# A change to a kernel

A Trainium2 kernel in raw Bass. Each change is traced through the code before it is run; then its result is given, and at the end why.

## The inputs

From the reference program:

~~~python
kernel_name = 'mk_sandwich_d1_jaxref_r4_da72ca'
_drawn_inputs = setup_inputs
def setup_inputs(seed: int=0):
    np.random.seed(seed)
    _w = jnp.asarray
    def _L0_attn_setup():
        import jax, jax.numpy as jnp
        import numpy as np
        DIM = 256
        DIM_HEAD = 64
        HEADS = DIM // DIM_HEAD
        B, N = (2, 512)
        LN_EPS = 1e-05
        RMS_EPS = 1e-08
        def _rmsnorm(x, gamma):
            d = x.shape[-1]
            norm = jnp.linalg.norm(x, axis=-1, keepdims=True) * d ** (-0.5)
            return x / jnp.maximum(norm, RMS_EPS) * gamma
        def _layernorm(x, gamma, beta):
            mu = jnp.mean(x, axis=-1, keepdims=True)
            var = jnp.var(x, axis=-1, keepdims=True)
            return (x - mu) * jax.lax.rsqrt(var + LN_EPS) * gamma + beta
        key = jax.random.key(seed)
        ks = jax.random.split(key, 8)
        s = DIM ** (-0.5)
        return {'x': jax.random.normal(ks[0], (B, N, DIM), dtype=jnp.float32), 'ln_gamma': jnp.ones((DIM,), jnp.float32), 'ln_beta': jnp.zeros((DIM,), jnp.float32), 'q_gamma': jnp.ones((DIM_HEAD,), jnp.float32), 'k_gamma': jnp.ones((DIM_HEAD,), jnp.float32), 'w_q': jax.random.normal(ks[1], (DIM, DIM), jnp.float32) * s, 'w_k': jax.random.normal(ks[2], (DIM, DIM), jnp.float32) * s, 'w_v': jax.random.normal(ks[3], (DIM, DIM), jnp.float32) * s, 'w_o': jax.random.normal(ks[4], (DIM, DIM), jnp.float32) * s, 'b_o': jnp.zeros((DIM,), jnp.float32)}
    _L0_attn_in = _L0_attn_setup()
    def _L0_ffn_setup():
        import jax, jax.numpy as jnp
        import numpy as np
        B, S, H, E = (2, 2048, 256, 8)
        SCALE = 0.5
        key = jax.random.key(seed)
        k1, k2 = jax.random.split(key)
        x = jax.random.normal(k1, (B, S, H), dtype=jnp.float32)
        gate_w = jax.random.normal(k2, (E, H), dtype=jnp.float32) * 0.02
        coeff = SCALE * (1.0 + 0.05 * jnp.arange(E, dtype=jnp.float32))
        expert_w = coeff[:, None, None] * jnp.eye(H, dtype=jnp.float32)
        return {'x': x, 'gate_w': gate_w, 'expert_w': expert_w}
    _L0_ffn_in = _L0_ffn_setup()
    _d = {'L0_attn_x': _L0_attn_in['x'], 'L0_attn_ln_gamma': _L0_attn_in['ln_gamma'], 'L0_attn_ln_beta': _L0_attn_in['ln_beta'], 'L0_attn_q_gamma': _L0_attn_in['q_gamma'], 'L0_attn_k_gamma': _L0_attn_in['k_gamma'], 'L0_attn_w_q': _L0_attn_in['w_q'], 'L0_attn_w_k': _L0_attn_in['w_k'], 'L0_attn_w_v': _L0_attn_in['w_v'], 'L0_attn_w_o': _L0_attn_in['w_o'], 'L0_attn_b_o': _L0_attn_in['b_o'], 'L0_ffn_gate_w': _L0_ffn_in['gate_w'], 'L0_ffn_expert_w': _L0_ffn_in['expert_w']}
    _x0 = _d['L0_attn_x']
    _d['L0_attn_x'] = jax.random.normal(jax.random.fold_in(jax.random.key(seed), 1), (2, 2048, 256), dtype=_x0.dtype)
    del _x0
    return _d
def setup_inputs(seed=0):
    import zlib
    import numpy as np
    out = dict(_drawn_inputs(seed))
    spreads = {'L0_attn_ln_gamma': (1.0, 0.2),
     'L0_attn_ln_beta': (0.0, 0.1),
     'L0_attn_q_gamma': (1.0, 0.2),
     'L0_attn_k_gamma': (1.0, 0.2),
     'L0_attn_b_o': (0.0, 0.1)}
    factors = {}
    for name, (base, spread) in spreads.items():
        noise = np.random.default_rng([zlib.crc32(name.encode()), seed]).standard_normal(out[name].shape)
        drawn = base * np.exp(spread * noise) if base else spread * noise
        out[name] = jnp.asarray(drawn.astype(out[name].dtype))
    for name, factor in factors.items():
        out[name] = (out[name] * factor).astype(out[name].dtype)
    return out
~~~

## The kernel

This version passes the check below. Parts that the changes do not touch are left out, as marked.

~~~python
import math
from contextlib import ExitStack
import concourse.bass as bass
from concourse import mybir
def build(nc, x, wqkvT, woT, weT, wgT, ln_gamma, ln_beta, q_gamma, k_gamma, b_o, out):
    f32, f32r, u32 = mybir.dt.float32, mybir.dt.float32r, mybir.dt.uint32
    f16, bf16 = mybir.dt.float16, mybir.dt.bfloat16
    ALU, ACT, AX = mybir.AluOpType, mybir.ActivationFunctionType, mybir.AxisListType
    P = 128
    NB, N, D = x.shape
    DH = q_gamma.shape[0]
    H = D // DH
# ... lines 13 to 16 left out
    NG = NT // TG
    QB = 1024
    NQB = N // QB
    QT = QB // P
# ... lines 21 to 33 left out
    NTOK = NB * N
# ... lines 35 to 45 left out
    DG = D + NE
    NP = NT // 2
    MS = NT + 2 * TG
    BY_POOL = (NB - 1) * NP
    with ExitStack() as ctx:
        def sb(name, shape, dt):
            return ctx.enter_context(nc.sbuf_tensor(name, shape, dt))
# ... lines 53 to 96 left out
        at = (NPR - IN_K) * 2 * RW
# ... lines 98 to 123 left out
        eps = sb("eps", [P, 2], f32)
# ... lines 125 to 129 left out
        qmD = sb("qmD", [H, H], f32)
        top, root2, quot = (sb(n, [P, H], f32) for n in ("top", "root2", "quot"))
        nbias = sb("nbias", [P, NQB, H], f32)
        rl = sb("rl", [P, 2, QT], f32)
        e_f2 = e_f32[:, 2 * QB:]
        dump = [e_f32[:, i * D:(i + 1) * D] for i in range(4)]
        def scratch(at, shape, rows=P):
            n = math.prod(shape)
            a = e_f2[0:rows, at:at + n]
            return a.rearrange("p (a b) -> p a b", b=shape[1]) if len(shape) == 2 else a
        MT = 2 * max(gb - ga for _, ga, gb in PASSES)
        gs, prank, pge, prow = (scratch(i * MT * NE, (MT, NE)) for i in range(4))
        pz, pdn, pon, pdd, pup = (scratch(4 * MT * NE + i * NE, (NE,)) for i in range(5))
        prowf = scratch(4 * MT * NE + 5 * NE, (MT,))
        LATE = NSL - 2 * EARLY
        MARKS = (len(PASSES) + 1) * NE
        v32 = v_mm[:, :, :].rearrange("p a c -> p (a c)").bitcast(f32)
        tcmp = v32[0:1, 0:LATE * MARKS].rearrange("p (a b) -> p a b", b=MARKS)
        tnew = v32[0:1, LATE * MARKS:LATE * MARKS + LATE]
        fcmp = sb("fcmp", [1, 2 * EARLY, NE], f32)
        fnew = sb("fnew", [1, 2 * EARLY], f32)
# ... lines 151 to 157 stand in the diff
        absent = e_x[:, :, :].rearrange("p s n -> p (s n)")[:, 0:2 * RW].bitcast(u32)
        zero8 = sb("zero8", [P, NE], f32)
        chunk_id = sb("chunk_id", [1, NSL], f32)
        cnt, chk, old, full = (sb(n, [P, 2, NE], f32) for n in ("cnt", "chk", "old", "full"))
        inc = sb("inc", [P, len(PASSES) + 2, NE], f32)
        rowat = sb("rowat", [P, NB * NT], u32)
        eoff = sb("eoff", [1, NSL], u32)
        usum, usd, urs = (sb(n, [P, 2, 2], f32) for n in ("usum", "usd", "urs"))
        banks = ctx.enter_context(nc.psum_tensor("banks", [P, 8 * BANK], f32))
        def bank(i, n=1):
            return banks[:, i * BANK:(i + n) * BANK]
        ps_S = [bank(2 * i, 2) for i in range(3)]
        ps_O = bank(6, 2).rearrange("p (b c) -> p b c", c=BANK)[:, :, 0:QT // 2 * (DH + 1)].rearrange(
            "p b (q c) -> p b q c", c=DH + 1)
        ps_T = bank(0, 2).rearrange("p (k c) -> p k c", k=KH)
        ps_QK = [bank(2), bank(3)]
        ps_V = [bank(4)[:, 0:D], bank(5)[:, 0:D]]
        ps_VG = [bank(4)[:, 0:DG], bank(5)[:, 0:DG]]
        ps_TQ = bank(6).bitcast(f16)[:, 0:H * P]
        ps_TK = bank(7).bitcast(f16)[:, 0:H * P]
        ps_TQK = bank(6, 2).bitcast(f16).rearrange("p (a c) -> p a c", a=2)[:, :, 0:H * P].rearrange("p a (h n) -> p a h n", h=H)
        ps_Y = [[bank(2 + i % 2 * 2 + t)[:, 0:DG] for t in range(2)] for i in range(NP)]
# ... lines 180 to 191 left out
        ps_gm = bank(5)[:, 0:NE]
        WSLOTS = NT // 2 // KH
        raw_we = x_all[:, 0:KH * WSLOTS, :].rearrange("p (k e) d -> p k e d", k=KH)
        raw_q = q_T[:, :].bitcast(f32)
        raw_wqkv = raw_q[:, 0:KH * 3 * D].rearrange("p (k n) -> p k n", k=KH)
        raw_wo = raw_q[:, KH * 3 * D:KH * 4 * D].rearrange("p (k n) -> p k n", k=KH)
        raw_wg = sb("raw_wg", [P, KH, NE], f32)
        CQ, CESC, CV, CIV = (c_[:, i:i + 1] for i in range(4))
        CESC2 = c_[:, 16:17]
        tmp = [c_[:, i:i + 1] for i in range(4, 16)]
        def sems(names):
            return [sem("s_" + n) for n in names.split()]
        s_x, s_small, s_wq, s_wo, s_we, s_init, s_sc = (sem("s_" + n) for n in "x small wq wo we init sc".split())
        s_rt = [sem(f"s_rt{i}") for i in range(NPR)]
        s_o = [sem(f"s_o{i}") for i in range(NOT)]
        s_wx = [sem(f"s_wx{i}") for i in range(NE // 2)]
        s_cast = [sem(f"s_cast{i}") for i in range(NHI)]
        s_kc = [sem(f"s_kc{i}") for i in range(NG)]
        s_id, s_ones, s_wf, s_qg, s_q2 = sems("id ones wf qg q2")
        s_xr, s_xw, s_tid, s_wI, s_wl2 = sems("xr xw tid wI wl2")
        s_prep, s_const, s_ws, s_woc, s_wgc, s_bc, s_wm, s_b2, s_bq, s_wl = sems("prep const ws woc wgc bc wm b2 bq wl")
# ... lines 213 to 219 stand in the diff
        s_prepA, s_wh, s_bh, s_wt, s_sd, s_yh, s_sq, s_vh, s_nr, s_hi, s_ke, s_mx = sems("prepA wh bh wt sd yh sq vh nr hi ke mx")
        s_E, s_EhA, s_ah, s_y2, s_r1, s_r2, s_xn, s_weh = sems("E EhA ah y2 r1 r2 xn weh")
        s_hh, s_us, s_ur, s_warm, s_baseA = sems("hh us ur warm baseA")
        s_prepP, s_T, s_P, s_T2, s_mxT, s_mxB = sems("prepP T P T2 mxT mxB")
        s_S, s_PV, s_T3, s_Y, s_R, s_TX, s_U, s_WT, s_WG = sems("S PV T3 Y R TX U WT WG")
        x_d = x.rearrange("b (t p) d -> p (b t) d", p=P)
        out_rows = out.rearrange("b n d -> (b n) d")
        rows_d = nc.dram_tensor("rows_d", (NSL * P, RW), f32).ap()
        def spread(ap, axis, n):
            ap = ap.unsqueeze(axis)
            shape = list(ap.shape)
            shape[axis] = n
            return ap.to_broadcast(shape)
        def means(n, count):
            return slice(n % MS, n % MS + count)
        def normal_done(engine, n):
            engine.wait_ge(s_xp, min(n, 2 * BY_POOL))
            if n > 2 * BY_POOL:
                engine.wait_ge(s_xn, n - 2 * BY_POOL)
        def tiles(q):
            return min(2, NPG - 2 * q)
# ... lines 241 to 248 left out
        def groups(body):
            for gi in range(NG):
                body(gi, first=gi == 0, last=gi == NG - 1)
# ... lines 252 to 269 left out
        def _(sp):
# ... lines 271 to 277 left out
            for gi in range(1, NG):
# ... lines 279 to 286 left out
            def turned_keys(b):
                for gi in range(NG):
# ... lines 289 to 301 left out
            for b in range(0, NB):
# ... lines 303 to 308 left out
                for gi in range(NG if b + 1 < NB else 0):
                    g = (b + 1) * NG + gi
                    normal_done(sp, (g - NG + 1) * TG)
# ... lines 312 to 314 left out
            for q in range(NPR):
                if q == 0:
                    sp.wait_ge(s_S, NB * ALL)
                    sp.wait_ge(s_sc, (NB - 1) * NT * 16)
                if q == EARLY:
                    sp.wait_ge(s_sc, NB * NT * 16)
# ... lines 321 to 324 left out
        def _(pool):
# ... lines 326 to 328 left out
            for i, v in enumerate((LN_EPS, LN_EPS ** 2)):
                pool.memset(eps[:, i:i + 1], v).then_inc(s_eps, 1)
# ... lines 331 to 349 left out
            pool.iota(tid[:, :], [[P, NB * NT]], base=0, channel_multiplier=1).then_inc(s_tid, 1)
# ... lines 351 to 368 left out
            def name_tokens(b, gi):
                pool.wait_ge(s_T3, b * NP + min(TG // 2 * (gi + 1) + 1, NP))
                own, n = slice(gi * TG, (gi + 1) * TG), (b * NG + gi) * TG
                pool.tensor_copy(x1_all[:, own, D], mv[:, means(n, TG), 0]).then_inc(s_mean, 1)
                pool.tensor_copy(x1_all[:, own, D + 2].bitcast(u32), tid[:, n:n + TG]).then_inc(s_tid, 1)
            def x1_normal(b, i):
                pr = b * NP + i
                pool.wait_ge(s_k2, pr + 1)
                for t in range(2):
                    n = 2 * pr + t
                    pool.tensor_scalar(x1_all[:, 2 * i + t, 0:D], x_all[:, 2 * i + t, :], mv[:, n % MS, 0:1], r2[:, i % 2, t:t + 1],
                                       ALU.subtract, ALU.mult).then_inc(s_xp, 1)
            def scatter_tile(b, i):
# ... lines 382 to 384 left out
                pool.wait_ge(s_tid, TIDS + b * NG + i // TG + 1)
                pool.wait_ge(s_mean, b * NG + i // TG + 1)
# ... lines 387 to 403 left out
            for b in range(0, NB):
                for gi in range(0, NG):
                    for t in range(TG):
                        n = (b * NG + gi) * TG + t
# ... lines 408 to 435 left out
                for gi in range(NG if b + 1 < NB else 0):
# ... lines 437 to 439 left out
                if b == NB - 1:
# ... lines 441 to 452 left out
        def _(act):
# ... lines 454 to 457 left out
            act.activation(warm[:, :], ones[:, 0:1], ACT.Sqrt).then_inc(s_prepA, 1)
            def prepare():
                act.wait_ge(s_wq, 16)
                act.activation(sq[1].rearrange("p (k d) -> p k d", k=KH), raw_wqkv[:, :, 2 * D:3 * D], ACT.Square,
                               accum_out=part[:, 0:1]).then_inc(s_prepA, 1)
                act.wait_ge(s_small, 128)
                act.activation(sq[0][:, 0:KH], gam[:, :], ACT.Square, accum_out=part[:, 1:2]).then_inc(s_prepA, 1)
                act.activation(sq[0][:, KH:2 * KH], bet[:, :], ACT.Square, accum_out=part[:, 2:3]).then_inc(s_prepA, 1)
                for k in range(KH):
                    act.activation(wqkv_h[:, k, 0:3 * D], raw_wqkv[:, k, :], ACT.Copy, scale=gam[:, k:k + 1]).then_inc(s_wh, 1)
# ... lines 468 to 473 left out
            def output_weight_sums():
                act.wait_ge(s_prep, 6)
                act.activation(tmp[7], tmp[6], ACT.Sqrt).then_inc(s_prepA, 1)
                act.wait_ge(s_wo, 16)
                for k in range(KH):
                    act.activation(sq[1][:, k * D:(k + 1) * D], raw_wo[:, k, :], ACT.Copy, accum_out=wosum[:, k:k + 1]).then_inc(s_woc, 1)
                act.activation(sq[0][0:3, 0:D], bo_row[:, :], ACT.Copy, accum_out=bsum[:, :]).then_inc(s_bc, 1)
# ... lines 481 to 498 left out
            def u_squares(q):
# ... lines 500 to 502 left out
                for t in range(tiles(q)):
                    act.activation(dump[q % 2 * 2 + t], ps_U[q % NU][:, t, :], ACT.Square, accum_out=usum[:, q % 2, t:t + 1]).then_inc(s_us, 1)
            def u_root(q):
# ... lines 506 to 508 left out
                act.activation(usd[:, q % 2, :], usum[:, q % 2, :], ACT.Sqrt, bias=eps[:, 0:1], scale=1.0 / D).then_inc(s_ur, 1)
            def second_base(q):
# ... lines 511 to 513 left out
                act.activation(ot[q % NOT][:, 1, :], rt[q][:, 1, 0:D], ACT.Identity, bias=rt[q][:, 1, D:D + 1],
                               scale=rt[q][:, 1, D + 1:D + 2]).then_inc(s_baseA, 1)
            for b in range(0, NB):
                def root(g):
                    act.wait_ge(s_eps, 2)
                    act.wait_ge(s_dve, g * LN_OPS + 2 * TG)
                    act.activation(sd[:, g % 3, :], mv[:, means(g * TG, TG), 1], ACT.Sqrt, bias=eps[:, 1:2], scale=1.0 + LN_EPS).then_inc(s_sd, 1)
                def high_y(g):
# ... lines 522 to 524 left out
                    if g // NG * NP > 0:
                        act.wait_ge(s_Y, g // NG * NP)
                    act.activation(y_both[g % 2][0][:, :, :], ps_T, ACT.Copy).then_inc(s_yh, 1)
                def squares(n, at, t):
                    act.wait_ge(s_P, n + 1)
                    if n - 1 > 0:
                        act.wait_ge(s_ss, n - 1)
                    if n == 0:
                        act.wait_ge(s_bc, 1)
                    if n == 1:
                        act.wait_ge(s_woc, KH)
                    act.activation(sq[t % 2], ps_QK[t % 2], ACT.Square).then_inc(s_sq, 1)
                    if n == 0:
                        act.wait_ge(s_cv, 2)
                    act.activation(v_mm[:, at * H:(at + 1) * H, 0:DH], ps_V[t % 2].rearrange("p (h d) -> p h d", h=H),
                                   ACT.Copy, scale=CV).then_inc(s_vh, 1)
                    act.activation(x_gate[:, at, :], ps_VG[t % 2][:, D:], ACT.Copy,
                                   scale=sd[:, n // TG % 3, t:t + 1]).then_inc(s_vh, 1)
                def group_normal(g, gi, half):
                    act.wait_ge(s_nf, g - g // NG)
                    act.wait_ge(s_T, g)
                    for t in range(half * TG // 2, (half + 1) * TG // 2):
                        act.activation(xhat[:, t, :], x_all[:, gi * TG + t, :], ACT.Identity, bias=off[:, t:t + 1],
                                       scale=rs[:, t:t + 1]).then_inc(s_xh, 1)
                def high_expert(w):
                    e, k = w // KH, w % KH
                    act.wait_ge(s_wm, 2 * w + 2)
                    act.activation(we_h[:, k, e * D:(e + 1) * D], raw_we[:, k, e % WSLOTS, :], ACT.Identity,
                                   bias=wmean[:, w:w + 1]).then_inc(s_weh, 1)
                def norms(n):
                    act.wait_ge(s_ss, n + 1)
                    act.activation(nr[:, :], ss[:, :], ACT.Sqrt, scale=1.0 / (DH * KSCALE ** 2)).then_inc(s_nr, 1)
                def high_qk(n, t):
                    qn, qs = qk_n[t % 2], qk_s[t % 2]
                    act.wait_ge(s_qg, n + 1)
                    if n - 1 > 0:
                        act.wait_ge(s_T2, n - 1)
                    hi = DH * swapped(n % NT)
                    act.activation(qs[:, :, hi:hi + DH], qn.rearrange("p (h d) -> p h d", d=DH), ACT.Copy).then_inc(s_hi, 1)
                def move_qk(n, at):
                    if n == 0:
                        act.wait_ge(s_wf, 2)
                    act.wait_ge(s_T2, n + 1)
                    a = 1 + swapped(at)
                    act.activation(qk_T[:, 0:a + 1:a, :].rearrange("p a (h n) -> p a h n", h=H)[:, :, :, at * P:(at + 1) * P],
                                   ps_TQK, ACT.Copy).then_inc(s_ke, 1)
                def move_k(n, at):
                    act.wait_ge(s_T2, n + 1)
                    act.activation(k_T[:, swapped(at), :].rearrange("p (h n) -> p h n", h=H)[:, :, at * P:(at + 1) * P],
                                   ps_TK.rearrange("p (h n) -> p h n", h=H), ACT.Copy).then_inc(s_ke, 1)
                def root_of_largest():
                    act.wait_ge(s_mxB, b * NQB + 1)
                    act.activation(top[:, :], ps_mB[0], ACT.Sqrt, scale=4.0).then_inc(s_mx, 1)
                def a_act(gi, first=False, last=False):
# ... lines 579 to 587 stand in the diff
                        if t == 2 and gi + 2 < NG:
                            root(g + 2)
                        if n == 0:
                            transposed_output_weights()
                        if n == 1:
                            gate_of_output()
                        if t == 2 and not last:
                            high_y(g + 1)
                        if not (first and t < 2):
                            move_qk(n - 2, at - 2)
                        if t == 0 and not last and n:
                            if first:
                                group_normal(g + 1, gi + 1, 0)
                            group_normal(g + 1, gi + 1, 1)
                        if t == TG - 1 and gi + 2 < NG:
                            group_normal(g + 2, gi + 2, 0)
                        if t == 1 and last:
                            root_of_largest()
                if b == 0:
                    root(0)
                    prepare()
# ... lines 609 to 611 left out
                    root(1)
                    group_normal(1, 1, 0)
                    group_normal(1, 1, 1)
                groups(a_act)
                end = b * NT + NT
                def exp_step(hh, h, k):
# ... lines 618 to 625 left out
                    act.activation(whole[s % ALL % NEF], ps_S[s % ALL % 3], ACT.Exp, bias=bias_of(h, k // NT), scale=CESC).then_inc(s_E, 1)
# ... lines 627 to 641 left out
                        if h == 0 and k == 1:
                            move_k(end - 1, NT - 1)
                        if expert_at(hh * STEPS + k - 5) is not None:
                            high_expert(expert_at(hh * STEPS + k - 5))
                if 2 * b > 0:
                    act.wait_ge(s_warm, 2 * b)
                act.activation(warm[:, :], ones[:, 0:1], ACT.Exp).then_inc(s_warm, 1)
                head_act(b, 0)
                for h in range(1, H):
                    head_act(b, h)
                def high_attention(i):
                    pr = b * NP + i
                    at = i % 2 * 2 * P
                    act.wait_ge(s_T3, pr + 1)
                    if pr - 3 > 0:
                        act.wait_ge(s_Y, pr - 3)
                    act.activation(y_both[i // 2 % 2][0][:, :, at:at + 2 * P].rearrange("p k (t c) -> p k t c", t=2), ps_T3[i % 2], ACT.Copy).then_inc(s_ah, 1)
                def y_squares(i):
                    pr = b * NP + i
                    if pr - 1 > 0:
                        act.wait_ge(s_r1, pr - 1)
# ... lines 663 to 676 stand in the diff
                        act.wait_ge(s_x1, 2 * pr + t + 1)
                        act.activation(x1_all[:, 2 * i + t, 0:D], x_all[:, 2 * i + t, :], ACT.Square, bias=mv[:, (2 * pr + t) % MS, 0:1],
                                       scale=-1.0, accum_out=x1_all[:, 2 * i + t, D + 1:D + 2]).then_inc(s_b1, 1)
                    act.wait_ge(s_b1, 2 * pr + 2)
                    dev = x1_all[:, 2 * i:2 * i + 2, D + 1]
                    act.activation(dev, dev, ACT.Sqrt, bias=eps[:, 0:1], scale=1.0 / D).then_inc(s_r2, 1)
                def x1_normal(i):
                    pr = b * NP + i
                    act.wait_ge(s_k1x, pr - BY_POOL + 1)
                    for t in range(2):
                        act.activation(x1_all[:, 2 * i + t, 0:D], x_all[:, 2 * i + t, :], ACT.Identity, bias=shift[:, i % 2, t:t + 1],
                                       scale=r2[:, i % 2, t:t + 1]).then_inc(s_xn, 1)
                high_attention(0)
                round_step((b + 1) * ALL - 1)
                high_attention(1)
                act.wait_ge(s_warm, 2 * b + 1)
                act.activation(warm[:, :], ones[:, 0:1], ACT.Sqrt).then_inc(s_warm, 1)
                act.wait_ge(s_S, (b * H + H) * STEPS)
                for i in range(NP):
                    y_squares(i)
                    y_root(i)
                    if i == NP - 2 and b + 1 < NB:
                        root((b + 1) * NG)
                    if i == NP - 1 and b + 1 < NB:
                        high_y((b + 1) * NG)
                    if i + 2 < NP:
                        high_attention(i + 2)
                    if i >= 1:
                        x1_deviation(i - 1)
                    if b * NP + i - 2 >= BY_POOL:
                        x1_normal(i - 2)
                if b + 1 < NB:
                    x1_deviation(NP - 1)
                else:
                    x1_deviation(NP - 1)
                    x1_normal(NP - 2)
                    high_rows(0)
                    high_rows(1)
                    x1_normal(NP - 1)
            for q in range(NPR):
                if 0 < q < NPR - 1 and q + 1 != EARLY:
                    high_rows(q + 1)
                if act_bases(q):
                    second_base(q)
                u_squares(q)
                u_root(q)
                if q + 1 == EARLY:
                    high_rows(EARLY)
        @block.vector
        def _(dve):
# ... lines 727 to 828 left out
            for b in range(0, NB):
                def group_stats(g, gi, half):
                    dve.wait_ge(s_x, g * 16 + 16)
                    for t in range(half * TG // 2, (half + 1) * TG // 2):
                        dve.bn_stats(st[:, t, :], x_all[:, gi * TG + t, :]).then_inc(s_dve, 1)
                def group_aggregates(g):
                    dve.wait_ge(s_dve, g * LN_OPS + TG)
                    for t in range(TG):
                        dve.bn_aggr(mv[:, (g * TG + t) % MS, :], st[:, t, :]).then_inc(s_dve, 1)
                def whole_group_stats(g, gi):
                    group_stats(g, gi, 0)
                    group_stats(g, gi, 1)
                    group_aggregates(g)
                def group_normal(g, gi):
                    dve.wait_ge(s_sd, g + 1)
                    dve.reciprocal(rs[:, :], sd[:, g % 3, :]).then_inc(s_dve, 1)
                    dve.wait_ge(s_dve, g * LN_OPS + 2 * TG + 1)
                    if g > 0:
                        dve.wait_ge(s_T, g)
                    for t in range(TG):
                        dve.tensor_scalar(xhat[:, t, :], x_all[:, gi * TG + t, :],
                                          mv[:, (g * TG + t) % MS, 0:1], rs[:, t:t + 1], ALU.subtract, ALU.mult).then_inc(s_xh, 1)
# ... lines 851 to 884 left out
                    qs = qk_s[t % 2]
                    hi = DH * swapped(at)
                    lo = DH - hi
                    dve.tensor_tensor(qs[:, :, lo:lo + DH], qk_n[t % 2].rearrange("p (h d) -> p h d", d=DH),
                                      qs[:, :, hi:hi + DH], ALU.subtract).then_inc(s_lo, 1)
                    dve.wait_ge(s_q2, n + 1)
                    dve.tensor_reduce(qn2[:, at:at + 1, :].rearrange("p o h -> p (o h)"),
                                      q_sq[:, :].rearrange("p (h d) -> p h d", d=DH), AX.X, ALU.add).then_inc(s_qs, 1)
                def expert_mean(w):
                    e, k = w // KH, w % KH
                    dve.wait_ge(s_wI, w + 1)
                    dve.tensor_reduce(wesum[:, w:w + 1], raw_we[:, k, e % WSLOTS, :], AX.X, ALU.add).then_inc(s_wm, 1)
                    dve.wait_ge(s_wm, 2 * w + 1)
                    dve.tensor_scalar(wmean[:, w:w + 1], wesum[:, w:w + 1], -1.0 / D, None, ALU.mult).then_inc(s_wm, 1)
                def low_expert(w):
                    e, k = w // KH, w % KH
                    cols = slice(e * D, (e + 1) * D)
                    dve.wait_ge(s_weh, w + 1)
                    dve.scalar_tensor_tensor(out=we_l[:, k, cols], in0=raw_we[:, k, e % WSLOTS, :], scalar=wmean[:, w:w + 1],
                                             in1=we_h[:, k, cols].bitcast(f32), op0=ALU.add, op1=ALU.subtract).then_inc(s_wl2, 1)
                def a_dve(gi, first=False, last=False):
# ... lines 906 to 913 stand in the diff
                        if n < 2:
                            normal_qk(n, t)
                        if t < 2 and gi + 2 < NG:
                            group_stats(g + 2, gi + 2, t)
                        if t == 1 and gi + 2 < NG:
                            group_aggregates(g + 2)
                        if n >= 2:
                            normal_qk(n, t)
                        if first and t == 0:
                            for p, (pb, ga, gb) in enumerate(PASSES):
                                if pb == b - 1 and gb == NP:
                                    page(p)
                        if n == 1:
                            gate_of_output()
                        if not (first and t < 1):
                            low_qk(n - 1, at - 1, t - 1)
                        if t == 2 and not last:
                            low_y(g + 1)
                        if t == 2 and gi + 2 < NG:
                            normal_factors(g + 2)
                        if gi == NG - 2 and t == 3:
# ... lines 935 to 937 left out
                        if last and t == 2:
                            bias(0)
# ... lines 940 to 953 left out
                def root_of_largest(qb):
# ... lines 955 to 961 left out
                    dve.tensor_tensor(root2[:, :], root2[:, :], quot[:, :], ALU.add).then_inc(s_rsum, 1)
                def bias(qb):
                    if qb == 0:
                        if b == 0:
                            dve.tensor_scalar(CESC2, tmp[3], -0.5, None, ALU.mult).then_inc(s_rsum, 1)
                            dve.wait_ge(s_rsum, 1)
                        dve.wait_ge(s_mx, b + 1)
                        dve.tensor_scalar(nbias[:, 0, :], top[:, :], CESC2, TOP, ALU.mult, ALU.add).then_inc(s_nb, 1)
                    else:
                        dve.wait_ge(s_rsum, b + 2)
# ... lines 972 to 976 left out
                if b == 0:
                    whole_group_stats(0, 0)
                    group_normal(0, 0)
# ... lines 980 to 982 left out
                    whole_group_stats(1, 1)
# ... lines 984 to 995 left out
                def parts(hh, h, k):
# ... lines 997 to 1006 left out
                    elif dve_casts(s):
                        dve.wait_ge(s_EhD, casts(dve_casts, s))
# ... lines 1009 to 1011 left out
                def round_step(s):
# ... lines 1013 to 1017 left out
                    dve.tensor_copy(high[s % ALL % NHI], whole[s % ALL % NEF]).then_inc(s_EhD, 1)
# ... lines 1019 to 1040 left out
                def low_attention(i):
                    pr = b * NP + i
                    at = i % 2 * 2 * P
                    hi, lo = y_both[i // 2 % 2]
                    dve.wait_ge(s_ah, pr + 1)
                    dve.tensor_tensor(lo[:, :, at:at + 2 * P].rearrange("p k (t c) -> p k t c", t=2), ps_T3[i % 2],
                                      hi[:, :, at:at + 2 * P].rearrange("p k (t c) -> p k t c", t=2).bitcast(f32), ALU.subtract).then_inc(s_al, 1)
                def head_dve(b, h):
                    hh = b * H + h
                    for k in range(STEPS):
                        if k % NT == OUT and k >= NT:
                            move_out(h, k // NT - 1)
                        if k == OUT and h:
                            move_out(h - 1, NQB - 1)
                        if h == H - 1 and k == STEPS - 2:
                            low_attention(0)
                        if expert_at(hh * STEPS + k + 1) is not None:
                            expert_mean(expert_at(hh * STEPS + k + 1))
                        if expert_at(hh * STEPS + k - 5) is not None:
                            low_expert(expert_at(hh * STEPS + k - 5))
                        parts(hh, h, k)
                        if h == 0 and k == 0:
                            round_step(b * ALL + FIRST_BY_DVE)
                            largest_out(1)
                        if h == 0 and k == 4:
                            root_of_largest(1)
                            bias(1)
                        if b == NB - 1 and h == 1 and k == NT // 2:
                            first_pages()
# ... lines 1070 to 1075 stand in the diff
                    dve.reciprocal(rs1[:, i % 2, :], sd1[:, i % 2, :]).then_inc(s_k1, 1)
                    dve.wait_ge(s_k1, pr + 1)
                def residual(i):
                    pr = b * NP + i
                    if pr == 0:
                        dve.wait_ge(s_xw, KH * WSLOTS * 16)
                    if 2 * i == XT:
                        dve.wait_ge(s_xr, (b + 1) * (NEF - 4) * 16)
                    for t in range(2):
                        dve.scalar_tensor_tensor(out=x_all[:, 2 * i + t, :], in0=ps_Y[i][t][:, 0:D],
                                                 scalar=rs1[:, i % 2, t:t + 1], in1=x_all[:, 2 * i + t, :], op0=ALU.mult, op1=ALU.add).then_inc(s_x1, 1)
                def gate_scores(i):
                    at = 2 * (i - max(ga for pb, ga, gb in PASSES if pb == b and ga <= i))
                    for t in range(2):
                        dve.scalar_tensor_tensor(out=gs[:, at + t, :], in0=ps_Y[i][t][:, D:], scalar=rs1[:, i % 2, t:t + 1],
                                                 in1=x_gate[:, 2 * i + t, :], op0=ALU.mult, op1=ALU.add).then_inc(s_gs, 1)
                def x1_factors(i):
                    pr = b * NP + i
                    dve.wait_ge(s_r2, pr + 1)
                    if 2 * (pr - 1) > 0:
                        normal_done(dve, 2 * (pr - 1))
                    dve.reciprocal(r2[:, i % 2, :], x1_all[:, 2 * i:2 * i + 2, D + 1]).then_inc(s_k2, 1)
                    if pr >= BY_POOL:
                        dve.wait_ge(s_k2, pr + 1)
                        dve.scalar_tensor_tensor(out=shift[:, i % 2, :], in0=mv[:, means(2 * pr, 2), 0], scalar=-1.0, in1=r2[:, i % 2, :],
                                                 op0=ALU.mult, op1=ALU.mult).then_inc(s_k1x, 1)
# ... lines 1102 to 1150 left out
                    dve.wait_ge(s_pg, n + 9)
                    dve.tensor_tensor(pdd[:, :], pon[:, :], o0, ALU.subtract).then_inc(s_pg, 1)
                    dve.wait_ge(s_pg, n + 10)
                    dve.tensor_tensor(g_, g_, spread(pdd[:, :], 1, nt), ALU.mult).then_inc(s_pg, 1)
                    dve.scalar_tensor_tensor(out=pup[:, :], in0=pdn[:, :], scalar=0.0, in1=pdd[:, :], op0=ALU.is_gt, op1=ALU.mult).then_inc(s_pg, 1)
                    dve.wait_ge(s_pg, n + 11)
                    dve.tensor_tensor(g_, g_, spread(o0, 1, nt), ALU.add).then_inc(s_pg, 1)
                    dve.wait_ge(s_pg, n + 12)
                    dve.tensor_tensor(o1, o0, pup[:, :], ALU.add).then_inc(s_pg, 1)
                    dve.wait_ge(s_pg, n + 13)
                    dve.scalar_tensor_tensor(out=w_, in0=g_, scalar=float(P), in1=r_, op0=ALU.mult, op1=ALU.add).then_inc(s_pg, 1)
                    dve.wait_ge(s_pg, n + 15)
                    dve.tensor_tensor(w_, w_, hot[:, 0:nt, :], ALU.mult).then_inc(s_pg, 1)
                    dve.wait_ge(s_pg, n + 16)
                    dve.tensor_reduce(prowf[:, 0:nt], w_, AX.X, ALU.add).then_inc(s_pg, 1)
                    dve.wait_ge(s_pg, n + 17)
                    dve.tensor_copy(rowat[:, b * NT + ga * 2:b * NT + gb * 2], prowf[:, 0:nt]).then_inc(s_pg, 1)
                def passes(wanted, i):
                    for p, (pb, ga, gb) in enumerate(PASSES):
                        if pb == b and gb == i + 1:
                            wanted(p)
# ... lines 1172 to 1179 stand in the diff
                        passes(choose, i)
                        residual(i)
# ... lines 1182 to 1204 stand in the diff
            base(0)
            low_rows(1)
            base(1)
            finish(0)
            table_marks()
            low_rows(2)
            base(2)
            finish(1)
            table_sums()
            low_rows(3)
            base(3)
            finish(2)
            table_offsets()
            finish(3)
            low_rows(EARLY)
            base(EARLY)
            for q in range(EARLY, NPR):
                if EARLY < q < EARLY + 3:
                    base(q)
                    finish(q - 1)
                if q + 1 < NPR:
# ... lines 1226 to 1231 left out
        def _(pe):
# ... lines 1233 to 1317 left out
            def keep_running(count):
                for _ in range(count):
                    pe.matmul(bank(7).rearrange("p (a b) -> p a b", b=P), ident16[:, :], spread(ident16[:, :], 1, BANK // P),
                              start=True, stop=True)
            def rows_T(q):
                pe.wait_ge(s_rt[q], 16)
                if q < 2:
                    pe.wait_ge(s_al, NB * NP - 1 + q)
# ... lines 1326 to 1335 left out
            def expert(q, first):
                pe.wait_ge(s_hl, q + 1)
                if q < NU:
                    pe.wait_ge(s_x1, NB * NT - 2 + q // 2 * 2)
                if 2 * (q - NU + 1) > 0:
                    pe.wait_ge(s_fin, 2 * (q - NU + 1))
                for t, w in enumerate(first):
# ... lines 1343 to 1345 left out
            for b in range(0, NB):
# ... lines 1347 to 1351 left out
                def a_pe(gi, first=False, last=False):
                    g = b * NG + gi
                    for t in range(TG):
# ... lines 1355 to 1365 left out
                        if t == 1 and first and b:
                            keep_running(12)
# ... lines 1368 to 1373 left out
                        if not (first and t < 1) and not (last and t == TG - 1):
# ... lines 1375 to 1394 left out
                pe.wait_ge(s_ys, b * NG + 1)
# ... lines 1396 to 1441 left out
                def pv(hh, h, k):
# ... lines 1443 to 1446 left out
                    for q in range(QT):
                        first = j == 0 and q % (QT // 2) == 0
                        if first:
# ... lines 1450 to 1453 left out
                        pe.matmul(o, high[s % ALL % NHI][:, at], v[:, 0:DH + 1], start=first, stop=False, skip_group_check=True)
# ... lines 1455 to 1526 left out
                def project_attention(i):
                    pe.wait_ge(s_al, b * NP + i + 1)
                    if 2 * (b * NP + i - 1) > 0:
                        pe.wait_ge(s_gs if b + 1 < NB else s_x1, 2 * (b * NP + i - 1))
                    for t in range(2):
                        ins = products(ps_Y[i][t], three(i % 2 * 2 + t, wo_h, wo_l, 0, DG, *y_both[i // 2 % 2]) + [(ones3[:, :], bo3[:, :])])
                    ins.then_inc(s_Y, 1)
# ... lines 1534 to 1544 left out
                    ins.then_inc(s_R, 1)
                def passes(i):
                    for p, (pb, ga, gb) in enumerate(PASSES):
                        if pb == b and gb == i + 1:
                            ranks(p)
                pe.wait_ge(s_E, (b * H + H) * STEPS - 1)
                attention_T(0)
                attention_T(1)
                for k in range(STEPS - LAG, STEPS):
                    if k == STEPS - 2:
                        pe.wait_ge(s_E, (b * H + H) * STEPS)
                        project_attention(0)
                    pv(b * H + H - 1, H - 1, k)
                for i in range(NP):
                    if i:
                        project_attention(i)
                    if i + 2 < NP:
                        attention_T(i + 2)
                    elif b == NB - 1:
                        rows_T(i + 2 - NP)
                    if b == NB - 1 and i == NP - 1:
                        keep_running(8)
# ... lines 1567 to 1573 stand in the diff
                    passes(NP - 1)
                    keep_running(8)
            pe.wait_ge(s_weh, NE * KH)
            pe.wait_ge(s_wl2, NE * KH)
            pe.wait_ge(s_fir, 5)
            for q in range(NPR):
                if q == EARLY:
                    rows_T(q)
                if 0 < q < NPR - 1 and q + 1 != EARLY:
                    rows_T(q + 1)
                if q == EARLY:
                    keep_running(3)
                    pe.wait_ge(s_tab, 5)
                if q % AHEAD == 0:
                    loaded = offsets(q)
                expert(q, loaded[q % AHEAD * 2:q % AHEAD * 2 + tiles(q)])
                if q < NPR - 1:
                    keep_running(2)
def kernel(**inputs):
    import numpy as np
    import concourse.bacc as bacc
    from concourse.bass_utils import run_bass_kernel_spmd
# ... lines 1596 to 1617 left out
~~~

## The check

Each version is built for the chip and then run in the instruction-level simulator with its race detector on. The run must end, and the outputs must be finite and agree with the reference within bounds. A version can fail by a data race, a semaphore race, a deadlock, NaN or inf, wrong values, a read of memory that it has not written, or a refusal by the build. The simulator fills memory that was never written with NaN and refuses most reads of bytes that still belong to an earlier tile.

## Change 1, to the kernel above

~~~diff
--- before.py
+++ after.py
@@ -151,7 +151,9 @@
         gm = sb("gm", [P, MT], f32)
         hot = sb("hot", [P, MT, NE], f16)
         rank = sb("rank", [P, NE], f32)
-        vsum, sd1, rs1 = (sb(n, [P, 2, 2], f32) for n in ("vsum", "sd1", "rs1"))
+        sd1, rs1 = (sb(n, [P, 2, 2], f32) for n in ("sd1", "rs1"))
+        ymv = sb("ymv", [P, 2, 2, 2], f32)
+        yst = sb("yst", [P, 6], f32)
         r2, shift = (sb(n, [P, 2, 2], f32) for n in ("r2", "shift"))
         ones16, before16 = (sb(n, [P, P], f16) for n in ("ones16", "before16"))
         tid = sb("tid", [P, NB * NT], u32)
@@ -213,7 +215,7 @@
         s_dve, s_dq, s_eps, s_xh, s_ys, s_ss, s_qkn, s_lo, s_vl, s_qe, s_qs, s_mxD, s_nb = sems("dve dq eps xh ys ss qkn lo vl qe qs mxD nb")
         s_ful, s_fir, s_cv = sems("ful fir cv")
         s_nf = sem("s_nf")
-        s_xp, s_mean, s_k1x, s_rsum, s_EhD = sems("xp mean k1x rsum EhD")
+        s_xp, s_mean, s_k1x, s_rsum, s_EhD, s_yv = sems("xp mean k1x rsum EhD yv")
         s_El, s_Oev, s_root = sems("El Oev root")
         s_rl, s_al, s_k1, s_x1, s_b1, s_k2, s_base, s_gs, s_hot, s_pg, s_tab = sems("rl al k1 x1 b1 k2 base gs hot pg tab")
         s_hl, s_uk, s_fin = sems("hl uk fin")
@@ -579,9 +581,9 @@
                     g = b * NG + gi
                     for t in range(TG):
                         n, at = g * TG + t, gi * TG + t
+                        squares(n, at, t)
                         if first and t == 0 and b:
                             root(g + 1)
-                        squares(n, at, t)
                         if not (first and t < 1):
                             high_qk(n - 1, t - 1)
                         norms(n)
@@ -663,14 +665,17 @@
                     act.wait_ge(s_Y, pr + 1)
                     if i == 0:
                         act.wait_ge(s_El, (b + 1) * ALL - 1)
-                    for t in range(2):
-                        act.activation(dump[i % 2 * 2 + t], ps_Y[i][t][:, 0:D], ACT.Square, accum_out=vsum[:, i % 2, t:t + 1]).then_inc(s_y2, 1)
+                    for t in range(2 if b == NB - 1 else 1):
+                        act.activation(dump[i % 2 * 2 + t], ps_Y[i][t][:, 0:D], ACT.Square, scale=D ** -0.5,
+                                       accum_out=ymv[:, i % 2, t, 1:2]).then_inc(s_y2, 1)
                 def y_root(i):
                     pr = b * NP + i
-                    act.wait_ge(s_y2, 2 * pr + 2)
+                    act.wait_ge(s_y2, pr + 1 + (i + 1 if b == NB - 1 else 0))
+                    if b < NB - 1:
+                        act.wait_ge(s_yv, 2 * pr + 2)
                     if pr - 1 > 0:
                         act.wait_ge(s_k1, pr - 1)
-                    act.activation(sd1[:, i % 2, :], vsum[:, i % 2, :], ACT.Sqrt, bias=eps[:, 0:1], scale=1.0 / D).then_inc(s_r1, 1)
+                    act.activation(sd1[:, i % 2, :], ymv[:, i % 2, :, 1], ACT.Sqrt, bias=eps[:, 0:1]).then_inc(s_r1, 1)
                 def x1_deviation(i):
                     pr = b * NP + i
                     for t in range(2):
@@ -906,8 +911,6 @@
                     g = b * NG + gi
                     for t in range(TG):
                         n, at = g * TG + t, gi * TG + t
-                        if first and t == 0 and b:
-                            whole_group_stats(g + 1, gi + 1)
                         sums(n, at, t)
                         if first and t == 0 and b:
                             normal_factors(g + 1)
@@ -1070,6 +1073,12 @@
                 head_dve(b, 0)
                 for h in range(1, H):
                     head_dve(b, h)
+                def y_variance(i):
+                    pr = b * NP + i
+                    dve.wait_ge(s_Y, pr + 1)
+                    dve.bn_stats(yst[:, :], ps_Y[i][1][:, 0:D]).then_inc(s_yv, 1)
+                    dve.wait_ge(s_yv, 2 * pr + 1)
+                    dve.bn_aggr(ymv[:, i % 2, 1, :], yst[:, :]).then_inc(s_yv, 1)
                 def output_scale(i):
                     pr = b * NP + i
                     dve.wait_ge(s_r1, pr + 1)
@@ -1172,8 +1181,12 @@
                 dve.wait_ge(s_tid, TIDS)
                 low_attention(1)
                 for i in range(NP):
+                    if b < NB - 1:
+                        y_variance(i)
                     if i + 2 < NP:
                         low_attention(i + 2)
+                    if i == NP - 3 and b + 1 < NB:
+                        whole_group_stats((b + 1) * NG, 0)
                     output_scale(i)
                     if b == NB - 1:
                         gate_scores(i)
@@ -1182,23 +1195,20 @@
                     else:
                         residual(i)
                         gate_scores(i)
-                    if i == NP - 2 and b + 1 < NB:
-                        group_normal((b + 1) * NG, 0)
-                    if i == NP - 3 and b + 1 < NB:
-                        whole_group_stats((b + 1) * NG, 0)
                     if i == NP - 1 and b + 1 < NB:
                         low_y((b + 1) * NG)
                     if i == 0:
                         move_out(H - 1, NQB - 1)
-                    late = 1 if b == NB - 1 else 2
-                    if i >= late:
-                        x1_factors(i - late)
+                    if i >= 1:
+                        x1_factors(i - 1)
+                    if i == NP - 3 and b + 1 < NB:
+                        group_normal((b + 1) * NG, 0)
                     if b + 1 < NB:
                         passes(choose, i)
                     else:
                         passes(page, i)
                 if b + 1 < NB:
-                    x1_factors(NP - 2)
+                    whole_group_stats((b + 1) * NG + 1, 1)
                 else:
                     low_rows(0)
                 x1_factors(NP - 1)
@@ -1567,7 +1577,7 @@
                     passes(i - 1)
                 if b + 1 < NB:
                     pe.wait_ge(s_al, b * NP + NP)
-                    keep_running(10)
+                    keep_running(2)
                     group_T((b + 1) * NG)
                     keep_running(10)
                 else:
~~~

### Trace

1. The diff in order.
 - Buffers: `vsum` is dropped; `ymv` [P,2,2,2] and `yst` [P,6] f32 are added in SBUF.
 - Semaphores: `s_yv` is added.
 - `a_act`: `squares(n, at, t)` now precedes `root(g + 1)` at a later batch's start.
 - `y_squares`: Square with scale D^-0.5 into `ymv[..., t, 1:2]`; both halves in the last batch, only t=0 in earlier ones; `s_y2`.
 - `y_root`: new `s_y2` count, a new wait on `s_yv`, reads `ymv[:, i % 2, :, 1]`, writes `sd1`; `s_r1`.
 - `a_dve`: `whole_group_stats(g + 1, gi + 1)` is removed.
 - `y_variance`: bn_stats on `ps_Y[i][1]`, then bn_aggr into `ymv[:, i % 2, 1, :]`; `s_yv` twice.
 - Vector tail loop: `y_variance(i)` first; `whole_group_stats((b+1)*NG, 0)` ahead of `output_scale`; `group_normal((b+1)*NG, 0)` moves from trip NP-2 to the end of trip NP-3; `x1_factors(i - 1)` in every batch; second group's stats after the loop.
 - PE: `keep_running(10)` becomes `keep_running(2)`.

2. Sizes. The input has shape (2, 2048, 256), so NB=2, N=2048, D=256, and with `P = 128` there are 16 token tiles per batch. `NP = NT // 2` gives 8. Only b=0 takes the new branch `b < NB - 1`.

3. New operands. `yst` holds 6 fp32 and receives statistics of 256 elements of `ps_Y[i][1][:, 0:D]`, one PSUM tensor input. The existing code does the same per tile with `bn_stats(st[:, t, :], ...)` followed by `bn_aggr(mv[...])`, whose output is mean at 0 and variance at 1. `ymv[:, i % 2, 1, :]` has two columns in that layout. ACT's accumulator writes `ymv[..., 0, 1:2]`, and `y_root` reads the two columns at index 1, both written before it. Memory changes by 8+6-4 = 10 fp32 per partition. These operands are well formed on the printed lines.

4. Does the split of one tile pair between two engines collide in PSUM? `ps_Y` is `bank(2 + i % 2 * 2 + t)`. For i=0 ACT reads bank 2 and Vector reads bank 3; for i=1 they read 4 and 5. Two different banks, so the reads do not meet. PE's rewrite of the pair for i+2 waits on `s_gs` for 2*(i+1) in b=0, which is `gate_scores(i)` on Vector, after `output_scale(i)` waited on `s_r1`, after `y_root` waited on both statistics. That reuse is ordered by semaphores.

5. Counts. In b=0 `s_y2` rises once per trip: trip 0 waits 1, trip 7 waits 8. In b=1, pr=8+i, the wait is (8+i+1)+(i+1) = 10+2i; the increments are 8+2(i+1) = 10+2i. They agree. `s_yv` rises 2 per trip in b=0 only: trip i waits 2i+2, and the inner wait `2 * pr + 1` separates bn_stats from bn_aggr. Those match too.

6. Are `yst` and `ymv` reused too early? `y_variance(i+1)` starts after `output_scale(i)` saw `s_r1`; `y_root(i)` had waited for `s_yv` 2i+2, so bn_aggr of trip i is complete and its input is free. `ymv` slot i%2 was read by `y_root(i-2)`, known complete from `output_scale(i-2)`. For ACT's own rewrite, `y_root(i-1)` waits on `s_yv` 2i, and Vector issues `y_variance(i-1)` after `output_scale(i-2)` has waited for `s_r1`. No overlap found.

7. What must happen for the moved `group_normal(4th-group-boundary, 0)`? With g=(b+1)*NG=NG at b=0, it begins `dve.wait_ge(s_sd, g + 1)`, so `s_sd` must reach NG+1. `s_sd` is incremented in `root`. In b=0 the calls are `root(0)`, `root(1)`, and in `a_act` `if t == 2 and gi + 2 < NG: root(g + 2)`, giving NG in total. The next is in ACT's tail: `if i == NP - 2 and b + 1 < NB: root((b + 1) * NG)`, that is, trip 6. This ACT line is not in the diff.

8. ACT's trip 6 runs `y_squares(6)`, `y_root(6)`, then `root(NG)`. The waits before it, for pr=6, are `s_Y` 7, `s_y2` 7, and the new `dve.`-side count `act.wait_ge(s_yv, 2 * pr + 2)` = 14. Only `y_variance` increments `s_yv` in the printed code, and the semaphore is new in this diff, so no unseen unchanged line can touch it. Seven calls, trips 0 to 6, are needed for 14.

9. Vector by hand, b=0.
 - Trip 0: `y_variance(0)` brings `s_yv` to 2; then output_scale, residual, scores.
 - Trip 4: `y_variance(4)` brings it to 10; `x1_factors(3)`.
 - Trip 5 (NP-3): `y_variance(5)` brings it to 12; `low_attention(7)`; `whole_group_stats(NG, 0)`; `output_scale(5)`; residual; scores; `x1_factors(4)`; then `group_normal(NG, 0)`, which waits for `s_sd` >= NG+1.
 - Trip 6: `y_variance(6)` would bring `s_yv` to 14, but it stands behind that wait in the same instruction stream.
 
10. So Vector waits for `root(NG)`. ACT reaches `root(NG)` only past `y_root(6)`, which waits for `s_yv` 14, and the value stays at 12. Could ACT run ahead by another route? Its stream is in order and `y_root(6)` stands before `root(NG)`. In the earlier code `group_normal` sat in trip 6 after `output_scale(6)`, by which time ACT's `y_root(6)` was past, so the cycle did not exist. Here it is closed: no timing releases it.

11. Remaining places. `root(g + 1)` after `squares` at b=1: Vector calls `normal_factors(g + 1)` after `sums`, which follows from the squares, so the reordered ACT line still feeds it. `s_dve` order stays group NG stats, its reciprocal, then group NG+1 stats, matching `LN_OPS` counting. The second group's stats wait on its own `s_x` value; their `mv` slots, tiles 20 to 23 of MS=24 (NT+2*TG, TG=4), are clear of tiles 0 to 15 used by the x1 norms. `x1_factors(i-1)` waits on `s_r2`, produced in ACT's trip i by `x1_deviation(i-1)`, which the last batch already did. In PE only dummy matmuls shrink. These sit mostly past the stop.

12. Weighing. Correction to step 11's TG=4: it follows from `t == 3` and `TG - 1` uses only loosely, and the verdict does not depend on it. The riskiest accesses, the shared `ymv` and split banks, close in steps 4 and 6. The certain fault is the cycle of steps 7 to 10: Vector at `s_sd` >= NG+1 before `y_variance(NP-2)`, ACT at `s_yv` >= 14 before `root(NG)`. It is met in the first batch, on every schedule, before any output value can be compared. The forecast is a deadlock.

Verdict before the run: it deadlocks (chance of passing: 2 in 100).

### Result

The version deadlocked.

~~~text
DeadlockException: Deadlock detected!
simulate(): machine quiescent with 15 timeline(s) still parked — deadlock:
  Core 0: DVE waits for ACT, ACT waits for DVE.
  Core 0: DVE is stuck at I-4520 (Reciprocal, kernel.py:849): s_sd (Sem212) is 4 and must be >= 5. ACT I-2397 (Activation, kernel.py:522) would add 1, but comes 3 instructions after I-2393, where ACT is stuck; 3 more instructions would add to it.
  Core 0: ACT is stuck at I-2393 (Even
~~~

## Trying a fix

Steps 7 to 10 found it: DVE's `s_sd` 4 of 5 is the moved `group_normal`; ACT, its line cut, precedes `root(NG)`. A repair needs that root in trip NP-3, after `high_attention(7)`, which `low_attention(7)` awaits before the statistics; after `x1_deviation(4)` also keeps ACT's earlier work first.

~~~diff
--- before.py
+++ after.py
@@ -701,6 +701,4 @@
                     y_squares(i)
                     y_root(i)
-                    if i == NP - 2 and b + 1 < NB:
-                        root((b + 1) * NG)
                     if i == NP - 1 and b + 1 < NB:
                         high_y((b + 1) * NG)
@@ -709,4 +707,6 @@
                     if i >= 1:
                         x1_deviation(i - 1)
+                    if i == NP - 3 and b + 1 < NB:
+                        root((b + 1) * NG)
                     if b * NP + i - 2 >= BY_POOL:
                         x1_normal(i - 2)
~~~

ACT now issues `root(NG)` before `y_root(6)`, so `s_sd` reaches 5 without `y_variance(6)`. Its own wait is for statistics that Vector issues in trip 5 after `low_attention(7)`, already fed by `high_attention(7)`. The semaphore totals are unchanged. The remaining risk is a fault past the old stop, such as the earlier second-group load against the `s_x` waits, whose ordering on the sync engine is left out. The repair most likely passes. Chance of passing: 85 in 100.

The patched version passed the check.

The run confirms that the cycle is gone and that the later code passes; the patched version was not run on a chip. The patch cures the fault and keeps the change, but ACT's `y_squares(6)` now stands behind the wait in `root(NG)`. "A repair needs that root in trip NP-3" is too strong: any place after `high_attention(7)` and before `y_root(6)` breaks the cycle, also the start of trip 6. Putting `group_normal` behind `y_variance(6)` in Vector's stream would break it too.

## Why change 1 failed

The rule comes from the code: two in-order streams hang when each waits for an increment queued behind the other's wait. A chip would hang too: the Trainium skill's "Debugging Trainium Hangs" lists unsatisfiable semaphore waits as a cause of hangs. Before the change, `y_root(6)` waited on Vector only through `s_k1`, for `output_scale(4)` of an earlier trip, so ACT could always go on to `root`.

The trace in hindsight. The forecast was right, and steps 7 to 10 decided it. Step 12 left TG=4 open; `NG` = 4 from the message and 16 tiles settle it. The list of waits in step 8 is incomplete: `y_squares(6)` also waits for `s_r1` 5 and `y_root(6)` for `s_k1` 5. Both are met by then, so the verdict does not change. Step 7 counted the calls of `root` although some ACT lines are left out; the message's `s_sd` of 4 bears the count out. The message is cut before it names what ACT waits for; that it is `s_yv` at 14 follows from the printed code.

To carry over. When a change moves a wait or an increment, or adds a wait, between two engines, write out both streams around it and check that the two waits do not each stand ahead of the increment that the other one needs. One increment ahead of the wait in its stream is enough to break such a cycle, as `root(NG)` is in the patch.
